# A change to a kernel

A Trainium2 kernel in raw Bass. Each change is traced through the code before it is run; then its result is given, and at the end why.

## The inputs

The reference program's inputs, by name, type and shape:

~~~text
x: float32 [3125, 128]
src: int32 [100000]
dst: int32 [100000]
edge_type_8: int32 [100000]
edge_weight1: float32 [100000, 1]
L0_gnn_W1l: float32 [128, 128]
L0_gnn_b1: float32 [128]
L0_gnn_W1r: float32 [128, 128]
L0_gnn_W2l: float32 [128, 128]
L0_gnn_b2: float32 [128]
L0_gnn_W2r: float32 [128, 128]
L1_gnn_q_w0: float32 [128, 128]
L1_gnn_q_b0: float32 [128]
L1_gnn_k_w0: float32 [128, 128]
L1_gnn_k_b0: float32 [128]
L1_gnn_v_w0: float32 [128, 128]
L1_gnn_v_b0: float32 [128]
L1_gnn_s_w0: float32 [128, 128]
L1_gnn_s_b0: float32 [128]
L1_gnn_q_w1: float32 [128, 128]
L1_gnn_q_b1: float32 [128]
L1_gnn_k_w1: float32 [128, 128]
L1_gnn_k_b1: float32 [128]
L1_gnn_v_w1: float32 [128, 128]
L1_gnn_v_b1: float32 [128]
L1_gnn_s_w1: float32 [128, 128]
L1_gnn_s_b1: float32 [128]
L2_gnn_Wq: float32 [128, 128]
L2_gnn_bq: float32 [128]
L2_gnn_Wk: float32 [128, 128]
L2_gnn_bk: float32 [128]
L2_gnn_Wv: float32 [128, 128]
L2_gnn_bv: float32 [128]
L2_gnn_Wo: float32 [128, 128]
L2_gnn_bo: float32 [128]
L2_gnn_edge_bias: float32 [8, 8]
L2_gnn_W1: float32 [128, 128]
L2_gnn_b1: float32 [128]
L2_gnn_W2: float32 [128, 128]
L2_gnn_b2: float32 [128]
L2_gnn_g1: float32 [128]
L2_gnn_be1: float32 [128]
L2_gnn_g2: float32 [128]
L2_gnn_be2: float32 [128]
L3_gnn_W1: float32 [128, 128]
L3_gnn_b1: float32 [128]
L3_gnn_W2: float32 [128, 128]
L3_gnn_b2: float32 [128]
~~~

## The kernel

This version passes the check below. Parts that the changes do not touch are left out, as marked.

~~~python
from contextlib import ExitStack
import concourse.bass as bass
from concourse import mybir
F32 = mybir.dt.float32
BF16 = mybir.dt.bfloat16
F8 = mybir.dt.float8e4
I32 = mybir.dt.int32
U8 = mybir.dt.uint8
ALU = mybir.AluOpType
ACT = mybir.ActivationFunctionType
AX = mybir.AxisListType
P = 128
N = 3125
E = 100000
D = 128
HEADS = 8
CH = D // HEADS
TYPES = 8
NB = 25
NX = N // NB
NP = P
NODES = NP * NB
EVEN = 112
GROUP = 14
GROUPS = 56
RING = 3
OUT = 2
LOOPS = GROUPS // RING
# ... lines 29 to 34 stand in the diff
CHUNKS = 784
SPANS = GROUPS // SHARE
MOVES = SHARE + 1
STEPS = GROUP * GROUPS
# ... lines 39 to 41 left out
LO = 64
HI = NODES // LO
AW = D + 2 * HEADS
# ... lines 45 to 50 stand in the diff
NEG = -1.0e30
SCALE = CH ** -0.5
EPS = 1e-5
SUM, ATT, MAX = "sum", "att", "max"
KINDS = [SUM, SUM, ATT, ATT, ATT, MAX, MAX]
PASSES = len(KINDS)
# ... lines 57 to 68 left out
def in_stages(phase, after=0):
# ... lines 70 to 74 left out
def out_last(phase, after=0):
# ... lines 76 to 80 left out
def ordered(phase, order, after=0):
# ... lines 82 to 85 left out
def job_plan():
    plan, at, done, by_vector, taken = {}, 0, [], [], {False: 0, True: 0}
# ... lines 88 to 100 left out
def gnn_kernel(nc, A):
    JOB, TAKEN, BY_VECTOR = job_plan()
    MARK = {}
    NORM = {}
    def job_end(name, b):
        first, n = JOB[name, b]
        return TAKEN[first + n - 1]
    ctx = ExitStack()
    with ctx:
        def sb(name, shape, dt=F32):
            return ctx.enter_context(nc.sbuf_tensor(name, shape, dt))
        def sem(name):
            return ctx.enter_context(nc.semaphore(name))
        def dram(name, shape, dt=F32):
            return nc.dram_tensor(name, shape, dt, kind="Internal").ap()
# ... lines 116 to 119 left out
        rows[MAX] = rows[SUM]
        dst_unsorted = dram("dst_unsorted", [EPAD], I32)
# ... lines 122 to 134 stand in the diff
        H = sb("H", [P, NB, D])
        KEEP = sb("KEEP", [P, NB * D])
        src_i = sb("src_i", [P, STEPS], I32)
        dst_i = sb("dst_i", [P, STEPS], I32)
        flags = sb("flags", [P, GROUPS, GROUP + 1])
        bias = sb("bias", [P, STEPS, HEADS])
        W = sb("W", [P, 20, D])
        brow3 = sb("brow3", [3, LINEAR, D], BF16)
        affine = sb("affine", [P, 4, D])
        ebias = sb("ebias", [P, TYPES, HEADS])
        ident = sb("ident", [P, P])
        upper = sb("upper", [HI, HI])
        ones_bf = sb("ones_bf", [3, P], BF16)
        lo_iota = sb("lo_iota", [P, LO])
        lo_iota_i = sb("lo_iota_i", [P, LO], I32)
        part_i = sb("part_i", [P, 1], I32)
        head_i = sb("head_i", [P, 1], I32)
# ... lines 152 to 164 stand in the diff
        chunk_i = sb("chunk_i", [P, SPANS], I32)
        chunk_bit = sb("chunk_bit", [P, 2, SPANS], I32)
# ... lines 167 to 172 left out
        before = sb("before", [P, 1], I32)
# ... lines 174 to 178 left out
        tails = sb("tails", [P, 3, D])
# ... lines 180 to 193 left out
        rinv = sb("rinv", [P, NB])
        rden = sb("rden", [P, NB, HEADS])
# ... lines 196 to 201 stand in the diff
        last_rows = arena[0:NP, 0:NB * AW]
        kvq = arena[0:NP, NB * AW:NB * AW + QBUF * PER_BANK * 3 * D].rearrange(
# ... lines 204 to 217 left out
        other = arena[:, 8 * STEPS:9 * STEPS]
        edges_back = arena[:, 0:4 * STEPS].bitcast(I32).rearrange("p (t c) -> p t c", c=4)
# ... lines 220 to 225 stand in the diff
        GD, GS = GROUP * D, (GROUP + 1) * D
        far_q = {k: (KEEP[:, 0:GD] if k == 4 else H[:, 0:GROUP, :].rearrange("p j f -> p (j f)"))
# ... lines 228 to 232 left out
        typef = work[:, NB * P:NB * P + STEPS]
        type_i = work[:, 6 * STEPS:7 * STEPS].bitcast(I32)
# ... lines 235 to 240 stand in the diff
            return a.rearrange("p (f t) -> p f t", t=GROUP + 1)[:, :, t]
        banks_ps = ctx.enter_context(nc.psum_tensor("banks_ps", [P, 4 * 512], F32))
        bank = [banks_ps[:, b * 512:(b + 1) * 512] for b in range(4)]
# ... lines 244 to 254 stand in the diff
        s_edges = sem("edges_loaded")
        s_weights = sem("weights_loaded")
        s_parts = sem("bias_parts_laid")
        s_const = sem("constants_made")
# ... lines 259 to 261 left out
        s_vec = sem("vec_done")
        s_pe = sem("pe_jobs")
        s_act = sem("act_jobs")
# ... lines 265 to 268 left out
        s_norm = sem("norm_scaled")
        s_table = sem("tables_stored")
# ... lines 271 to 287 left out
        s_store = [sem(f"rows_stored{o}") for o in range(OUT)]
        s_agg = sem("agg_groups")
        s_spread = sem("rows_spread")
        s_att = sem("att_steps")
        s_weigh = sem("weights_exped")
        s_rows = sem("att_rows_laid")
        s_hot = sem("hots_made")
        s_hist = sem("hist_groups")
        s_bias = sem("bias_steps")
        s_off = sem("offsets_summed")
# ... lines 298 to 303 stand in the diff
        s_head = sem("heads_landed")
        s_hexp = sem("head_exps")
        s_patch = sem("heads_stored")
        s_node = [sem(f"node_rows_landed{b}") for b in range(NBLK)]
# ... lines 308 to 315 stand in the diff
            return att_number(k) * (MOVES * SPANS) + g // SHARE * MOVES + 2 + g % SHARE
        def stored(k, g):
            return 16 * (k * (GROUPS // OUT) + g // OUT)
        def scanned(k, g):
            return sum(KINDS[j] != ATT for j in range(k)) * GROUPS + g + 1
        def per_att(k, each):
            return sum(each(j) for j in range(k) if KINDS[j] == ATT) * GROUPS
        A_STEPS = {k: 6 + (k == 4) for k in range(PASSES)}
        B_STEPS = 3
# ... lines 325 to 328 left out
        def after_a(k, g, i):
            first = A_STEPS[k] * g + B_STEPS * (g - 1)
            if isinstance(g, int) and g == 0:
                first = 0
# ... lines 333 to 355 left out
        def table_count(k):
            return 16 * NBLK * sum(KINDS[j] != ATT for j in range(k + 1))
        def kvq_stores(b):
            return 2
        def kvq_count(k, b):
            mine = range(b % QBUF, NBLK, QBUF)
            return 16 * (att_number(k) * sum(kvq_stores(i) for i in mine) + sum(kvq_stores(i) for i in mine if i <= b))
# ... lines 363 to 369 stand in the diff
            done = [0]
            def step(ins, mark=None):
                done[0] += 1
                ins.then_inc(s_vec, 1)
                v.wait_ge(s_vec, done[0])
                if mark:
                    MARK[mark] = done[0]
# ... lines 377 to 385 left out
            def moments(name, src, b):
                b0, b1 = BLOCKS[b]
                for i in range(b0, b1):
                    ins = v.bn_stats(bn_st[0:NP, i, :], src[0:NP, i, :])
                step(ins)
                for i in range(b0, b1):
                    ins = v.bn_aggr(mean_var[0:NP, i, :], bn_st[0:NP, i, :])
# ... lines 393 to 396 left out
            def rectified(src, dst, b):
                for i in range(*BLOCKS[b]):
                    ins = v.tensor_scalar(dst[0:NP, i, :], src[0:NP, i, :], mean_var[0:NP, i, 0:1], 0.0,
# ... lines 400 to 405 left out
            def mapped(name, src, dst, b, row, more, mark=None):
                for i in range(*BLOCKS[b]):
                    ins = v.scalar_tensor_tensor(src[0:NP, i, :], src[0:NP, i, :], mean_var[0:NP, i, 0:1],
# ... lines 409 to 411 left out
                for i in range(*BLOCKS[b]):
                    ins = v.scalar_tensor_tensor(dst[0:NP, i, :], src[0:NP, i, :], rinv[0:NP, i:i + 1], more(i),
                                                 ALU.mult, ALU.add)
                step(ins, mark)
            RANK_FIRST, RANK_EACH = 5, 2 + 3 * (STEPS // SEVERAL)
            def rank_edges():
# ... lines 418 to 439 left out
                first = RANK_FIRST + P * RANK_EACH
# ... lines 441 to 467 left out
            for stage, b in in_stages("start"):
                if stage == 0:
# ... lines 470 to 472 left out
                    moments("h0", XR, b)
# ... lines 474 to 480 stand in the diff
            step(v.tensor_copy(small[:, 0:1], before[:, :]))
# ... lines 482 to 486 left out
            step(v.tensor_scalar(unsorted_i[:, :], flag_ps[:, 301:302], 0.0, None, ALU.is_gt), "order")
            unsorted = v.value_load(unsorted_i[0:1, 0:1], min_val=0, max_val=1)
# ... lines 489 to 495 stand in the diff
            step(v.tensor_tensor(equal[:, 1:STEPS], dstf[:, 1:STEPS], dstf[:, 0:STEPS - 1], ALU.is_equal))
# ... lines 497 to 532 left out
            step(v.tensor_copy(iota_ps, lo_iota[:, :]))
            def plain_group(k, g):
# ... lines 535 to 551 stand in the diff
                                iota_ps[:, 0:width].unsqueeze(1).to_broadcast([P, GROUP, width]),
                                ALU.is_equal).then_inc(s_hot, 1)
            def edge_bias(g, part):
                first = g * GROUP
                g3 = g * 3
                ready(s_bias, g3 + part)
# ... lines 558 to 569 stand in the diff
            def part_a(k, g):
                s, b, first = g % RING, g % 2, g * GROUP
                n = 0
                def chain(ins):
                    nonlocal n
                    n += 1
                    ins.then_inc(s_att, 1)
# ... lines 577 to 597 left out
            def move_on(k, g):
                rows3, span = window[:, g // SHARE % 2, :, :], g // SHARE
                at = window_moved(k, g)
# ... lines 601 to 684 left out
            def finish_setup():
                v.wait_ge(s_far, 1)
                step(v.tensor_scalar(slow_i[:, :], flag_ps[:, 300:301], 0.0, None, ALU.is_gt))
                step(v.tensor_scalar(small[:, 6:7], flag_ps[:, 300:301], 0.0, None, ALU.is_equal))
                step(v.tensor_scalar(late[:, :], work[:, 5 * STEPS:6 * STEPS], 0.0, small[:, 6:7], ALU.is_gt, ALU.mult),
                     "windows")
                step(v.tensor_copy(typef, type_i[:, :]))
                v.wait_ge(s_flagT, 1)
                step(v.tensor_copy(whole[:, :], flag_ps[:, 0:P]))
# ... lines 694 to 705 stand in the diff
                    step(v.tensor_scalar(brow[:, bi[name], :], brow[:, bi[name], :], SCALE, None, ALU.mult))
                parts = brow3[0:1, :, :], brow_low[:, 0, :, :], brow_low[:, 1, :, :]
                rest = brow[:, 0:LINEAR, :]
                for i, part in enumerate(parts):
                    step(v.tensor_copy(part, rest), "biases")
                    if i < 2:
                        step(v.tensor_tensor(brow_rest, rest, part, ALU.subtract))
# ... lines 713 to 725 stand in the diff
                    part_a(k, 0)
                    for g in range(GROUPS):
# ... lines 728 to 736 left out
            def fence_flags():
                step(v.tensor_scalar(flags[:, :, :], flags[:, :, :], -1.0, -NEG, ALU.add, ALU.mult), "fences")
# ... lines 739 to 744 stand in the diff
                step(v.tensor_tensor_scan(end_sb[:, :], hist_tmp[:, :], deg_sb[:, :], 0.0, ALU.mult, ALU.add),
                     "row_totals")
# ... lines 747 to 779 left out
            def projected(k, name, b, n_w):
# ... lines 781 to 786 left out
                for i in range(b0, b1):
                    j = JOB[name, b][0] + i - b0
                    ps = bank[j % 4][0:NP, :]
# ... lines 790 to 911 left out
        def _(act):
# ... lines 913 to 1023 left out
            def run_pass(k):
# ... lines 1025 to 1028 left out
                        near_pass(k)
                    return
# ... lines 1031 to 1047 stand in the diff
                act.wait_ge(s_vec, MARK[f"head_in{k}"])
                act.activation(head_w[:, 1:3, :], head_w[:, 1:3, :], ACT.Exp).then_inc(s_hexp, 1)
# ... lines 1050 to 1056 left out
            act.wait_ge(s_vec, MARK["flags"])
# ... lines 1058 to 1127 left out
        def _(pe):
# ... lines 1129 to 1132 left out
            def turn(name, b, src):
                b0, b1 = BLOCKS[b]
                ps = open_bank(JOB[name, b][0])
                for i in range(b0, b1):
                    ins = pe.transpose(ps[:, (i - b0) * NP:(i - b0 + 1) * NP], src[0:NP, i, 0:D], ident[0:NP, 0:NP])
                ins.then_inc(s_pe, 1)
            def linear(name, b, xt, w_at, xt_name, b_at=None):
                b0, b1 = BLOCKS[b]
                ps = open_bank(JOB[name, b][0])[0:NP, 0:(b1 - b0) * D]
# ... lines 1142 to 1145 left out
                for i in range(b0, b1):
                    ins = pe.matmul(ps[:, (i - b0) * D:(i - b0 + 1) * D], xt[:, i * NP:(i + 1) * NP], W[:, w_at, :],
                                    start=b_at is None, stop=b_at is None or i == b1 - 1)
                ins.then_inc(s_pe, 1)
            def project(name, b, w_at, n_w, xt_name):
                b0, b1 = BLOCKS[b]
                pe.wait_ge(s_act, job_end(xt_name, b))
                for i in range(b0, b1):
                    ps = open_bank(JOB[name, b][0] + i - b0)
                    pe.matmul(ps[0:NP, 0:n_w * D], aT[:, i * NP:(i + 1) * NP], W[:, w_at:w_at + n_w, :],
                              start=True, stop=True).then_inc(s_pe, 1)
            def carry_turns(k):
                n = 3 if KINDS[k] == ATT else 1
                if KINDS[k] == ATT:
                    pe.wait_ge(s_vec, MARK[f"tails{k}"])
# ... lines 1161 to 1173 stand in the diff
                    ins = pe.matmul(hist_ps[0:PAIR * HI, 0:PAIR * LO],
                                    hot_hi[:, g % 2, j:j + PAIR, :].rearrange("p j n -> p (j n)"),
                                    hot_lo[:, g % 2, j:j + PAIR, :].rearrange("p j n -> p (j n)"),
                                    start=False, stop=False, skip_group_check=True)
                ins.then_inc(s_hist, 1)
            def join_pairs():
                pe.wait_ge(s_vec, MARK["pairs"])
                for i in range(PAIR):
# ... lines 1182 to 1188 stand in the diff
                    turn("T_h0", b, H)
            pe.wait_ge(s_vec, MARK["disorder"])
            pe.matmul(flag_ps[:, 301:302], carT[:, 1, :], small[:, 9:10], start=True, stop=True).then_inc(s_order, 1)
            pe.wait_ge(s_vec, MARK["whole"])
            pe.matmul(flag_ps[:, P:2 * P], tails[:, 1, :], ident[:, :], start=True, stop=True)
            pe.matmul(flag_ps[:, 0:P], tails[:, 0, :], ident[:, :], start=True, stop=True).then_inc(s_flagT, 1)
            pe.wait_ge(s_vec, MARK["far"])
# ... lines 1196 to 1203 stand in the diff
            pe.wait_ge(s_vec, MARK["row_totals"])
            pe.matmul(flag_ps[0:HI, 256:257], upper[:, :], end_sb[:, LO - 1:LO], start=True, stop=True)\
                .then_inc(s_off, 1)
            carry_turns(0)
            pe.wait_ge(s_vec, MARK["biases"])
# ... lines 1209 to 1211 left out
            for stage, b in in_stages("sage1"):
                if stage == 0:
                    pe.wait_ge(s_vec, MARK[f"agg0_{b}"])
                    turn("T_agg0", b, node_rows(0))
                elif stage == 1:
                    linear("lin0", b, aT, wi["L0_gnn_W1l"], "T_agg0")
# ... lines 1218 to 1223 stand in the diff
            for stage, b in in_stages("sage2"):
                if stage == 0:
                    pe.wait_ge(s_vec, MARK[f"agg1_{b}"])
# ... lines 1227 to 1229 left out
                elif stage == 4:
                    pe.wait_ge(s_norm, NORM["in2", b])
# ... lines 1232 to 1249 left out
            for stage, b in in_stages("graph"):
                if stage == 0:
                    pe.wait_ge(s_vec, MARK[f"att4_{b}"])
# ... lines 1253 to 1255 left out
                elif stage == 4:
                    pe.wait_ge(s_vec, MARK[f"ffn4_{b}"])
                    turn("T_ffn4", b, T2)
                elif stage == 5:
                    b0, b1 = BLOCKS[b]
                    ps = open_bank(JOB["up4", b][0])
                    pe.wait_ge(s_act, job_end("T_ffn4", b))
                    pe.matmul(ps[:, 0:(b1 - b0) * NP], W[:, wi["L2_gnn_W1"], :], KEEP[:, b0 * NP:b1 * NP],
# ... lines 1264 to 1269 stand in the diff
                    pe.wait_ge(s_vec, MARK[f"z5_{b}"])
# ... lines 1271 to 1276 stand in the diff
                    pe.wait_ge(s_vec, MARK[f"z6_{b}"])
# ... lines 1278 to 1281 left out
        def _(sp):
# ... lines 1283 to 1286 left out
            sp.dma_start(XR[NX:NP, :, :], by_part(A["x"])[0:NP - NX, :, :]).then_inc(s_spare, 16)
# ... lines 1288 to 1301 left out
            for b, (b0, b1) in enumerate(BLOCKS):
                sp.wait_ge(s_norm, NORM["h0", b])
                sp.dma_start(block_of(table[0], b), H[0:NP, b0:b1, :]).then_inc(s_table, 16)
            for i, n in enumerate(W_ORDER):
                sp.dma_start(W[:, i, :], A[n]).then_inc(s_weights, 16)
            for i, n in enumerate(B_ORDER):
                sp.dma_start(brow[:, i, :], A[n].unsqueeze(0)).then_inc(s_weights, 16)
            for i, n in enumerate(AFFINE):
                sp.dma_start(affine[:, i, :], A[n].partition_broadcast(P)).then_inc(s_weights, 16)
# ... lines 1311 to 1313 left out
            sp.dma_start(colb[:, :], A["L2_gnn_b1"].unsqueeze(1), allow_slow_non_contiguous=True)\
                .then_inc(s_weights, 16)
# ... lines 1316 to 1321 stand in the diff
                    else:
# ... lines 1323 to 1328 stand in the diff
                    .then_inc(s_brow, 16)
            def store_kvq(k, name):
                for b, (b0, b1) in enumerate(BLOCKS):
# ... lines 1332 to 1334 left out
                    sp.wait_ge(s_evict, job_end(name, b))
                    sp.dma_start(block_of(table[k], b), rows3[:, :, 0:2 * D]).then_inc(done, 16)
                    sp.dma_start(block_of(qtable[k], b), queries).then_inc(done, 16)
                for b in range(NBLK - QBUF, NBLK):
                    sp.wait_ge(s_kvq[b % QBUF], kvq_count(k, b))
                pairs = bass.AP(qtable[k].tensor, 0, [[CHUNK * D, CHUNKS], [1, QROWS * D]])
                sp.dma_start(qchunks[k], pairs).then_inc(s_chunks, 16)
# ... lines 1342 to 1370 left out
            for b, (b0, b1) in enumerate(BLOCKS):
                sp.wait_ge(s_norm, NORM["h5", b])
                sp.dma_start(block_of(table[5], b), H[0:NP, b0:b1, :]).then_inc(s_table, 16)
# ... lines 1374 to 1376 left out
            for b, (b0, b1) in enumerate(BLOCKS):
                sp.wait_ge(s_vec, MARK[f"result_{b}"])
                for p0, p1 in ((0, EVEN), (EVEN, NX)):
                    sp.dma_start(block_of(A["out"], b)[p0:p1, :, :], XR[p0:p1, b0:b1, :]).then_inc(s_out, 16)
            sp.wait_ge(s_out, 32 * NBLK)
# ... lines 1382 to 1387 stand in the diff
            pool.memset(ident[:, :], 0.0).then_inc(s_zero, 1)
            pool.memset(upper[:, :], 1.0).then_inc(s_zero, 1)
            pool.wait_ge(s_zero, 2)
            pool.affine_select(out=ident[:, :], in_=ident[:, :], compare_op=ALU.not_equal, fill=1.0, base=0,
                               pattern=[[-1, P]], channel_multiplier=1).then_inc(s_const, 1)
            pool.affine_select(out=upper[:, :], in_=upper[:, :], compare_op=ALU.is_gt, fill=0.0, base=0,
                               pattern=[[1, HI]], channel_multiplier=-1).then_inc(s_const, 1)
# ... lines 1395 to 1410 left out
            def run_pass(k):
# ... lines 1412 to 1414 left out
                else:
                    pool.wait_ge(s_table, table_count(k))
                if KINDS[k] != ATT:
# ... lines 1418 to 1424 stand in the diff
                with pool.If(slow > 0):
# ... lines 1426 to 1432 left out
                with pool.Else():
                    for g in range(GROUPS):
                        s, first = g % RING, g * GROUP
# ... lines 1436 to 1460 left out
            def place_edges():
                first, each = 5, 2 + 3 * (STEPS // SEVERAL)
# ... lines 1463 to 1465 left out
                with pool.Fori(1, P) as j:
                    pool.wait_ge(s_rank, j * each + first)
# ... lines 1468 to 1475 left out
                by_place = sorted_edges.rearrange("(p t) c -> p t c", t=STEPS)
# ... lines 1477 to 1483 stand in the diff
                place_edges()
            run_pass(0)
            fetch_nodes(0)
            pool.wait_ge(s_vec, MARK["windows"])
# ... lines 1488 to 1509 left out
~~~

## The check

Each version is built for the chip and then run in the instruction-level simulator with its race detector on. The run must end, and the outputs must be finite and agree with the reference within bounds. A version can fail by a data race, a semaphore race, a deadlock, NaN or inf, wrong values, a read of memory that it has not written, or a refusal by the build. The simulator fills memory that was never written with NaN and refuses most reads of bytes that still belong to an earlier tile.

## Change 1, to the kernel above

~~~diff
--- before.py
+++ after.py
@@ -29,6 +29,11 @@
 SPAN = GROUP
 SEVERAL = 28
 PAIR = 2
+PIECES = 5
+PICKS = {0: 2, 1: 3, 5: 3, 6: 3}
+PICK_FROM = 2
+KEPT = 3
+MADE = {0: [0, 1], 1: [2]}
 SHARE = 4
 CHUNK = 4
 QROWS = 2 * CHUNK
@@ -45,6 +50,7 @@
 PER_BANK = 4
 BLOCKS = [(b, min(b + PER_BANK, NB)) for b in range(0, NB, PER_BANK)]
 NBLK = len(BLOCKS)
+PIECE = NB // PIECES
 QBUF = 3
 LINEAR = 6
 BIASES = 17
@@ -122,13 +128,15 @@
         sorted_edges = dram("sorted_edges", [EPAD, 4], I32)
         node_info = dram("node_info", [2, HI * LO])
         bias_rows = dram("bias_rows", [BIASES * D])
+        kept_hots = dram("kept_hots", [(GROUPS - PICK_FROM) * KEPT, P, NB * P], F8)
         WINDOW_AT = RING * GROUP * 2 * D
         arena = sb("arena", [P, WINDOW_AT + 2 * QROWS * D])
         ring = arena[:, 0:RING * GROUP * 2 * D].rearrange("p (s j w) -> p s j w", s=RING, j=GROUP)
         window = arena[:, WINDOW_AT:WINDOW_AT + 2 * QROWS * D].rearrange("p (s r f) -> p s r f", s=2, r=QROWS)
         ring_plain = arena[:, 0:RING * GROUP * D].rearrange("p (s j w) -> p s j w", s=RING, j=GROUP)
         outs = sb("outs", [P, OUT * GROUP * AW])
-        out_plain = outs[:, 0:OUT * GROUP * D].rearrange("p (s j w) -> p s j w", s=OUT, j=GROUP)
+        out_plain = outs[:, 0:GROUP * D].rearrange("p (j w) -> p j w", j=GROUP)
+        sums_plain = outs[:, GROUP * D:(2 * GROUP + 1) * D]
         out_att = outs[:, :].rearrange("p (s j w) -> p s j w", s=OUT, j=GROUP)
         work = sb("work", [P, 8192])
         XR = sb("XR", [P, NB, D])
@@ -152,13 +160,20 @@
         zero_bf = sb("zero_bf", [P, PAIR * LO], BF16)
         bias_row = sb("bias_row", [P, 4 * D])
         near_idx = sb("near_idx", [P, RING, 2, GROUP], I32)
-        LO_AT = RING * GROUP * D
-        HI_AT = LO_AT + GROUP * LO
-        hot_lo = arena[:, LO_AT:HI_AT].bitcast(BF16).rearrange("p (b j n) -> p b j n", b=2, j=GROUP)
-        hot_hi = arena[:, HI_AT:HI_AT + GROUP * HI].bitcast(BF16).rearrange("p (b j n) -> p b j n", b=2, j=GROUP)
-        DECAY_AT, SUMS_AT = HI_AT + GROUP * HI, HI_AT + GROUP * HI + (GROUP + 1) * D
-        decay_plain = arena[:, DECAY_AT:SUMS_AT]
-        sums_plain = arena[:, SUMS_AT:SUMS_AT + (GROUP + 1) * D]
+        DECAY_AT = RING * GROUP * D
+        decay_plain = arena[:, DECAY_AT:DECAY_AT + (GROUP + 1) * D]
+        SOURCE_AT = DECAY_AT + (GROUP + 1) * D
+        pick_src = arena[:, SOURCE_AT:SOURCE_AT + 2 * P].rearrange("p (u n) -> p u n", u=2)
+        pick_tile = arena[:, SOURCE_AT + 2 * P:SOURCE_AT + 4 * P].bitcast(BF16).rearrange(
+            "p (b u e) -> p b u e", b=2, u=2)
+        TABLE_AT = WINDOW_AT + 2 * QROWS * D - 3 * NB * D // 2
+        parts3 = arena[:, TABLE_AT:TABLE_AT + 3 * NB * D // 2].bitcast(BF16).rearrange(
+            "p (a i f) -> p a i f", a=3, f=D)
+        h_flat = H[:, :, :].rearrange("p i f -> p (i f)")
+        tile_no = h_flat[:, 0:NB * P // 2].bitcast(BF16).rearrange("p (i e) -> p i e", e=P)
+        hot_small = h_flat[:, NB * P // 2:NB * P].bitcast(F8).rearrange("p (u n) -> p u n", u=2)
+        tile_base = sb("tile_base", [P, 1])
+        first_i = sb("first_i", [P, 1], I32)
         late = sb("late", [P, STEPS], U8)
         next_on = sb("next_on", [P, GROUPS], U8)
         chunk_on = sb("chunk_on", [P, 2, SPANS], U8)
@@ -196,6 +211,8 @@
         UA = sb("UA", [P, 2, 2, HEADS, GROUP + 1])
         MLS = sb("MLS", [P, RING, 2, HEADS, GROUP + 1])
         MS, LS = MLS[:, :, 0, :, :], MLS[:, :, 1, :, :]
+        hot_hi = MLS[:, :, :, :, :].rearrange("p s a h t -> p (s a h t)")[:, 0:GROUP * HI].bitcast(BF16).rearrange(
+            "p (b j n) -> p b j n", b=2, j=GROUP)
         fences = sb("fences", [P, 2, HEADS, GROUP + 1])
         DE = sb("DE", [P, 2, 2, HEADS, GROUP])
         LD = sb("LD", [P, 2, HEADS, GROUP + 1])
@@ -220,6 +237,8 @@
         MORE_AT = NB * P + STEPS + GROUP * TYPES * (1 + HEADS)
         bias_flat = bias[:, :, :].rearrange("p t h -> p (t h)")
         brow = bias_flat[0:1, NB * P:NB * P + 17 * D].rearrange("p (i f) -> p i f", f=D)
+        ROWS_AT = NB * P + 17 * D
+        hot_lo = bias_flat[:, ROWS_AT:ROWS_AT + GROUP * LO].bitcast(BF16).rearrange("p (b j n) -> p b j n", b=2, j=GROUP)
         LOW_AT = NB * P + STEPS
         brow_low = work[0:1, LOW_AT:LOW_AT + LINEAR * D].bitcast(BF16).rearrange("p (a i f) -> p a i f", a=2, f=D)
         brow_rest = work[0:1, LOW_AT + LINEAR * D:LOW_AT + 2 * LINEAR * D].rearrange("p (i f) -> p i f", f=D)
@@ -235,6 +254,17 @@
         hot_ty = work[:, NB * P + STEPS:NB * P + STEPS + GROUP * TYPES].rearrange("p (j k) -> p j k", k=TYPES)
         bias_k = work[:, NB * P + STEPS + GROUP * TYPES:MORE_AT].rearrange(
             "p (j h k) -> p j h k", k=TYPES, h=HEADS)
+        left = {k: (bias_flat if k == 0 else work)[:, 0:NB * D].rearrange("p (i f) -> p i f", f=D) for k in PICKS}
+        HOT = NB * P // 2
+        made_at = {(0, 0, 0): (bias_flat, 0), (0, 1, 0): (bias_flat, HOT),
+                   (0, 0, 1): (work, 2 * STEPS), (0, 1, 1): (work, LOW_AT + 17 * D),
+                   (1, 2, 0): (work, MORE_AT), (1, 2, 1): (work, MORE_AT + HOT)}
+        hot_made = {key: a[:, at:at + HOT].bitcast(BF16).rearrange("p (i e) -> p i e", e=P)
+                    for key, (a, at) in made_at.items()}
+        KEPT_AT = NB * P // 4
+        def kept_flat(k, b):
+            n = len(kept(k))
+            return work[:, b * n * KEPT_AT:(b + 1) * n * KEPT_AT].bitcast(F8).rearrange("p (u n) -> p u n", u=n)
         def by_edge(a):
             return a.rearrange("p (f t) -> p t f", t=GROUP + 1)[:, 1:GROUP + 1, :]
         def column(a, t):
@@ -244,11 +274,12 @@
         pair_ps = ctx.enter_context(nc.psum_tensor("pair_ps", [P, 4 * 512], F32))
         hist_ps, flag_ps = pair_ps[:, 0:512], pair_ps[:, 512:1024]
         iota_ps = flag_ps[:, 384:384 + LO]
-        ebias_ps = flag_ps[:, 448:448 + HEADS * TYPES].rearrange("p (h k) -> p h k", k=TYPES)
         cin_ps, cout_ps = pair_ps[:, 1024:1536], pair_ps[:, 1536:2048]
         msg = banks_ps[:, 0:GS]
         prod = pair_ps[:, 0:GD].rearrange("p (j f) -> p j f", j=GROUP)
         next_q = pair_ps[:, GD:GS]
+        pick_bank = [ps[:, 0:3 * D].rearrange("p (a f) -> p a f", a=3) for ps in (cin_ps, cout_ps, hist_ps)]
+        source_ps = {k: flag_ps[:, 0:len(units) * P].rearrange("p (u e) -> p u e", e=P) for k, units in MADE.items()}
         LA = banks_ps[:, GS:GS + HEADS * (GROUP + 1)].rearrange("p (h t) -> p h t", h=HEADS)
         s_x = [sem(f"x_loaded{b}") for b in range(NBLK)]
         s_spare = sem("spare_rows_filled")
@@ -298,6 +329,15 @@
         s_info = sem("node_info_stored")
         s_infold = sem("node_info_loaded")
         s_kvq = [sem(f"kvq_stored{i}") for i in range(QBUF)]
+        s_col = sem("pick_sources_laid")
+        s_across = sem("pick_sources_turned")
+        s_tile = sem("pick_tiles_numbered")
+        s_onehot = sem("pick_onehots_made")
+        s_small = sem("pick_onehots_narrowed")
+        s_kept = sem("pick_onehots_stored")
+        s_back8 = [sem(f"pick_onehots_loaded{b}") for b in range(2)]
+        s_pick = sem("rows_picked")
+        s_whole = sem("picked_rows_whole")
         s_cin = sem("carry_turned")
         s_cexp = sem("carry_exps")
         s_cout = sem("carry_turned_back")
@@ -308,8 +348,30 @@
         s_out = sem("output_stored")
         def uses(s, g=GROUPS):
             return len(range(s, g, RING))
+        def picks(k, g):
+            return PICKS[k] if k in PICKS and g >= PICK_FROM else 0
+        def made(k):
+            return MADE.get(k, [])
+        def kept(k):
+            return {1: [0, 1], 5: [0, 1, 2], 6: [0, 1, 2]}.get(k, [])
+        def step_of(u):
+            return GROUP - 1 - u
+        def pick_number(k, g, u):
+            return (GROUPS - PICK_FROM) * sum(PICKS[j] for j in PICKS if j < k) + (g - PICK_FROM) * PICKS[k] + u
+        def made_group(k, g):
+            return (GROUPS - PICK_FROM) * sum(bool(made(j)) for j in range(k)) + g - PICK_FROM
+        def made_number(k, g, i):
+            return (GROUPS - PICK_FROM) * sum(len(made(j)) for j in range(k)) + (g - PICK_FROM) * len(made(k)) + i
+        def loads(k, g):
+            return 16 * ((GROUPS - PICK_FROM) // 2 * sum(bool(kept(j)) for j in range(k)) + (g - PICK_FROM) // 2 + 1)
+        land_count = {}
+        so_far = [0] * RING
+        for pass_k in range(PASSES):
+            for group in range(GROUPS):
+                so_far[group % RING] += 16 * (GROUP - picks(pass_k, group))
+                land_count[pass_k, group] = so_far[group % RING]
         def landed(k, g):
-            return 16 * GROUP * (k * uses(g % RING) + uses(g % RING, g) + 1)
+            return land_count[k, g]
         def window_landed(k, span):
             return 16 * (att_number(k) * (SPANS // 2) + span // 2 + 1)
         def window_moved(k, g):
@@ -363,7 +425,7 @@
         def node_count(k, b):
             return 16 * (BLOCKS[b][1] - BLOCKS[b][0]) * (k + 1)
         def slot_out(k, g):
-            return (out_att if KINDS[k] == ATT else out_plain)[:, g % OUT, :, :]
+            return out_att[:, g % OUT, :, :] if KINDS[k] == ATT else out_plain
         block = ctx.enter_context(nc.Block())
         @block.vector
         def _(v):
@@ -474,7 +536,7 @@
                     rectified(XR, H, b)
                 elif stage == 1:
                     inverse_root("h0", b)
-            v.wait_ge(s_const, 4)
+            v.wait_ge(s_const, 5)
             v.wait_ge(s_edges, 16 * 9)
             v.wait_ge(s_before, 32)
             step(v.tensor_copy(dstf, dst_i[:, :]))
@@ -489,7 +551,7 @@
             with v.If(unsorted > 0):
                 rank_edges()
             step(v.tensor_copy(dstf, dst_i[:, :]), "ordered")
-            step(v.memset(out_plain[:, OUT - 1, GROUP - 1, :], 0.0))
+            step(v.tensor_copy(tile_base[:, :], first_i[:, :]))
             step(v.memset(window, 0.0))
             step(v.memset(zero_bf[:, :], 0.0))
             step(v.memset(equal[:, 0:1], 0.0))
@@ -535,17 +597,54 @@
                 ops = (ALU.mult, ALU.add) if KINDS[k] == SUM else (ALU.add, ALU.max)
                 v.wait_ge(s_spread, scanned(k, g))
                 v.tensor_tensor_scan(sums_plain, decay_plain, msg, 0.0, *ops).then_inc(s_agg, 1)
+                if PICK_FROM <= g + 1 < GROUPS:
+                    whole_rows(k, g + 1)
                 if k == 0:
                     hots(g, 0)
                     hots(g, 1)
                 if k == 1:
                     for part in range(3):
                         edge_bias(g, part)
+                if made(k) and g + 3 < GROUPS:
+                    one_hots(k, g + 3)
+            def whole_rows(k, g):
+                for u in range(PICKS[k]):
+                    v.wait_ge(s_pick, pick_number(k, g, u) + 1)
+                    v.tensor_reduce(ring_plain[:, g % RING, step_of(u), :], pick_bank[u].rearrange("p a f -> p f a"),
+                                    AX.X, ALU.add).then_inc(s_whole, 1)
+            def one_hots(k, g):
+                v.wait_ge(s_tile, made_group(k, g) + 1)
+                if g - 2 >= PICK_FROM:
+                    v.wait_ge(s_small, made_number(k, g - 2, len(made(k)) - 1) + 1)
+                for i, u in enumerate(made(k)):
+                    for piece in range(PIECES):
+                        t0, t1 = piece * PIECE, (piece + 1) * PIECE
+                        ins = v.tensor_tensor(hot_made[k, u, g % 2][:, t0:t1, :],
+                                              pick_tile[:, g % 2, len(made(k)) - 1 - i, :].unsqueeze(1).to_broadcast([P, PIECE, P]),
+                                              tile_no[:, t0:t1, :], ALU.is_equal)
+                    ins.then_inc(s_onehot, 1)
+            def take_apart(k):
+                if k in (0, 5):
+                    v.wait_ge(s_norm, NBLK if k == 0 else 4 * NBLK)
+                else:
+                    v.wait_ge(s_act, job_end("lin0" if k == 1 else "lin5", NBLK - 1))
+                rest = left[k]
+                step(v.tensor_copy(parts3[:, 0, :, :], H[:, :, :]))
+                step(v.tensor_tensor(rest, H[:, :, :], parts3[:, 0, :, :], ALU.subtract))
+                step(v.tensor_copy(parts3[:, 1, :, :], rest))
+                step(v.tensor_tensor(rest, rest, parts3[:, 1, :, :], ALU.subtract))
+                step(v.tensor_copy(parts3[:, 2, :, :], rest), f"parts{k}")
+                if made(k):
+                    v.wait_ge(s_table, table_count(k))
+                    v.wait_ge(s_act, job_end(f"T_h{k}", NBLK - 1))
+                    step(v.tensor_copy(tile_no, lo_iota[:, 1:NB + 1].unsqueeze(2).to_broadcast([P, NB, P])))
+                    one_hots(k, PICK_FROM)
             def hots(g, part):
                 b = g % 2
                 first = g * GROUP
                 if part == 0:
                     ready(s_hist, g)
+                    v.wait_ge(s_across, made_group(0, min(g + 3, GROUPS - 1)) + 1)
                 hot, width = ((hot_lo, LO), (hot_hi, HI))[part]
                 v.tensor_tensor(hot[:, b, :, :],
                                 lohi[:, part, first:first + GROUP].unsqueeze(2).to_broadcast([P, GROUP, width]),
@@ -558,12 +657,12 @@
                 if part == 0:
                     v.tensor_tensor(hot_ty[:, :, :],
                                     typef[:, first:first + GROUP].unsqueeze(2).to_broadcast([P, GROUP, TYPES]),
-                                    iota_ps[:, 0:TYPES].unsqueeze(1).to_broadcast([P, GROUP, TYPES]),
+                                    lo_iota[:, 0:TYPES].unsqueeze(1).to_broadcast([P, GROUP, TYPES]),
                                     ALU.is_equal).then_inc(s_bias, 1)
                 elif part == 1:
                     v.tensor_tensor(bias_k,
                                     hot_ty.unsqueeze(2).to_broadcast([P, GROUP, HEADS, TYPES]),
-                                    ebias_ps.unsqueeze(1).to_broadcast([P, GROUP, HEADS, TYPES]),
+                                    ebias[:, :, :].rearrange("p k h -> p h k").unsqueeze(1).to_broadcast([P, GROUP, HEADS, TYPES]),
                                     ALU.mult).then_inc(s_bias, 1)
                 else:
                     v.tensor_reduce(bias[:, first:first + GROUP, :], bias_k, AX.X, ALU.add).then_inc(s_bias, 1)
@@ -694,12 +793,10 @@
                 step(v.tensor_copy(contT[:, :], flag_ps[:, P:2 * P]))
                 step(v.tensor_scalar(contF[:, :], contT[:, :], -1.0, -NEG, ALU.add, ALU.mult))
                 step(v.tensor_scalar(fenceT[:, :], whole[:, :], -1.0, -NEG, ALU.add, ALU.mult))
-                step(v.memset(MLS[:, :, :, :, :], 0.0))
                 step(v.memset(LD[:, :, :, :], 0.0))
                 step(v.memset(ones_bf[:, :], 1.0))
             def prepare_weights():
                 v.wait_ge(s_weights, 16 * N_WEIGHTS)
-                step(v.tensor_copy(ebias_ps, ebias[:, :, :].rearrange("p k h -> p h k")))
                 for name in ("L1_gnn_q_w0", "L1_gnn_q_w1", "L2_gnn_Wq"):
                     step(v.tensor_scalar(W[:, wi[name], :], W[:, wi[name], :], SCALE, None, ALU.mult))
                 for name in ("L1_gnn_q_b0", "L1_gnn_q_b1", "L2_gnn_bq"):
@@ -713,13 +810,16 @@
                         rest = brow_rest
             def run_pass(k):
                 if KINDS[k] != ATT:
+                    if k == 0:
+                        finish_setup()
+                    take_apart(k)
                     for g in range(GROUPS):
-                        if k == 0 and g == GROUPS // 2:
-                            finish_setup()
                         if k == 0 and g == GROUPS * 3 // 4:
                             prepare_weights()
                         plain_group(k, g)
                     v.wait_ge(s_agg, scanned(k, GROUPS - 1))
+                    if made(k):
+                        v.wait_ge(s_kept, 16 * (made_group(k, GROUPS - 1) + 1))
                 else:
                     v.wait_ge(s_begun, att_number(k) + 1)
                     move_on(k, 0)
@@ -739,6 +839,7 @@
             def degrees():
                 v.wait_ge(s_hist, GROUPS + 2)
                 step(v.tensor_copy(hist_pairs[:, :], hist_ps[0:PAIR * HI, 0:PAIR * LO]), "pairs")
+                step(v.memset(MLS[:, :, :, :, :], 0.0))
                 v.wait_ge(s_hist, GROUPS + 3)
                 step(v.tensor_copy(deg_sb[:, :], hist_ps[0:HI, 256:256 + LO]))
                 step(v.memset(hist_tmp[:, :], 1.0))
@@ -1031,17 +1132,52 @@
                 act.wait_ge(s_act, job_end({0: "T_h0", 1: "T_h1", 5: "up4", 6: "lin5"}[k], NBLK - 1))
                 if k == 5:
                     act.wait_ge(s_evict, job_end("down4", NBLK - 1))
+                if made(k):
+                    lay_sources(k, PICK_FROM)
+                    number_tiles(k, PICK_FROM)
+                    lay_sources(k, PICK_FROM + 1)
                 for g in range(GROUPS + 1):
                     if g:
-                        act.wait_ge(s_agg, scanned(k, g - 1))
-                        act.wait_ge(s_store[(g - 1) % OUT], stored(k, g - 1))
-                        act.copy(out_plain[:, (g - 1) % OUT, :, :], by_edge(sums_plain)).then_inc(s_rows, 1)
+                        lay_sums(k, g - 1)
                     if g < GROUPS:
                         act.copy(decay_plain.rearrange("p (f t) -> p f t", t=GROUP + 1),
                                  flags[:, g, :].unsqueeze(1).to_broadcast([P, D, GROUP + 1]))
                         act.wait_ge(s_land[g % RING], landed(k, g))
+                        if picks(k, g):
+                            act.wait_ge(s_whole, pick_number(k, g, PICKS[k] - 1) + 1)
                         act.copy(by_edge(msg), ring_plain[:, g % RING, :, :])
-                        act.copy(column(msg, 0), column(sums_plain, GROUP) if g else zero_bf[:, 0:D])                            .then_inc(s_spread, 1)
+                        act.copy(column(msg, 0), column(sums_plain, GROUP) if g else zero_bf[:, 0:D])\
+                            .then_inc(s_spread, 1)
+                        if made(k) and PICK_FROM <= g + 2 < GROUPS:
+                            narrow(k, g + 2)
+                        if made(k) and g + 3 < GROUPS:
+                            number_tiles(k, g + 3)
+                        if made(k) and g + 4 < GROUPS:
+                            lay_sources(k, g + 4)
+            def lay_sums(k, g):
+                act.wait_ge(s_agg, scanned(k, g))
+                if g:
+                    act.wait_ge(s_store[(g - 1) % OUT], stored(k, g - 1) + 16)
+                elif k:
+                    for o in range(OUT):
+                        act.wait_ge(s_store[o], stored(k, 0))
+                act.copy(out_plain, by_edge(sums_plain)).then_inc(s_rows, 1)
+            def lay_sources(k, g):
+                first, n = g * GROUP + step_of(made(k)[-1]), len(made(k))
+                act.copy(pick_src[:, 0:n, :], src_i[:, first:first + n].unsqueeze(2).to_broadcast([P, n, P]))\
+                    .then_inc(s_col, 1)
+            def number_tiles(k, g):
+                n = len(made(k))
+                act.wait_ge(s_across, made_group(k, g) + 1)
+                act.activation(pick_tile[:, g % 2, 0:n, :], source_ps[k], ACT.Relu, bias=tile_base[:, 0:1])\
+                    .then_inc(s_tile, 1)
+            def narrow(k, g):
+                for i, u in enumerate(made(k)):
+                    act.wait_ge(s_onehot, made_number(k, g, i) + 1)
+                    if i == 0 and made_group(k, g):
+                        act.wait_ge(s_kept, 16 * made_group(k, g))
+                    act.copy(hot_small[:, i, :], hot_made[k, u, g % 2].rearrange("p i e -> p (i e)"), saturate=False)\
+                        .then_inc(s_small, 1)
             def carry_exps(k):
                 act.wait_ge(s_vec, MARK[f"carry_in{k}"])
                 act.activation(carE[:, :, :], carE[:, :, :], ACT.Exp).then_inc(s_cexp, 1)
@@ -1161,13 +1297,45 @@
                 else:
                     pe.wait_ge(s_rows, rows_base[k] + GROUPS)
                 for i in range(n):
-                    src = tails[:, i, :] if KINDS[k] == ATT else out_plain[:, OUT - 1, GROUP - 1, :]
+                    src = tails[:, i, :] if KINDS[k] == ATT else out_plain[:, GROUP - 1, :]
                     ins = pe.transpose(cin_ps[:, i * P:(i + 1) * P], src, ident[:, :])
                 ins.then_inc(s_cin, 1)
                 pe.wait_ge(s_vec, MARK[f"carry{k}"])
                 for i in range(n):
                     ins = pe.transpose(cout_ps[:, i * P:(i + 1) * P], tails[:, i, :], ident[:, :])
                 ins.then_inc(s_cout, 1)
+            def across(k, g):
+                pe.wait_ge(s_col, made_group(k, g) + 1)
+                for i in range(len(made(k))):
+                    ins = pe.matmul(source_ps[k][:, i, :], pick_src[:, i, :], ident[:, :], start=True, stop=True)
+                ins.then_inc(s_across, 1)
+            def pick(k, g):
+                for u in range(PICKS[k]):
+                    if u in kept(k):
+                        if u == 0:
+                            pe.wait_ge(s_back8[g % 2], loads(k, g))
+                        hot = kept_flat(k, g % 2)[:, u, :].rearrange("p (i e) -> p i e", e=P)
+                    else:
+                        pe.wait_ge(s_onehot, made_number(k, g, made(k).index(u)) + 1)
+                        hot = hot_made[k, u, g % 2]
+                    if g > PICK_FROM:
+                        pe.wait_ge(s_whole, pick_number(k, g - 1, u) + 1)
+                    for t in range(NB):
+                        ins = pe.matmul(pick_bank[u], hot[:, t, :], parts3[:, :, t, :],
+                                        start=t == 0, stop=t == NB - 1)
+                    ins.then_inc(s_pick, 1)
+            def pick_rows(k):
+                pe.wait_ge(s_vec, MARK[f"parts{k}"])
+                if made(k):
+                    across(k, PICK_FROM)
+                    across(k, PICK_FROM + 1)
+                for g in range(GROUPS):
+                    if PICK_FROM <= g + 2 < GROUPS:
+                        pick(k, g + 2)
+                    if k == 0:
+                        count_degrees(g)
+                    if made(k) and g + 4 < GROUPS:
+                        across(k, g + 4)
             def count_degrees(g):
                 pe.wait_ge(s_hot, (g + 1) * 2)
                 for j in range(0, GROUP, PAIR):
@@ -1182,7 +1350,7 @@
                     ins = pe.matmul(hist_ps[0:HI, 256:256 + LO], ident[0:PAIR * HI, i * HI:(i + 1) * HI],
                                     hist_pairs[:, i * LO:(i + 1) * LO], start=i == 0, stop=i == PAIR - 1)
                 ins.then_inc(s_hist, 1)
-            pe.wait_ge(s_const, 6)
+            pe.wait_ge(s_const, 7)
             for stage, b in in_stages("start"):
                 if stage == 2:
                     pe.wait_ge(s_norm, NORM["h0", b])
@@ -1196,8 +1364,7 @@
             pe.matmul(flag_ps[:, 300:301], carT[:, 1, :], small[:, 5:6], start=True, stop=True).then_inc(s_far, 1)
             pe.matmul(hist_ps[0:PAIR * HI, 0:PAIR * LO], zero_bf[:, 0:PAIR * HI], zero_bf[:, :], start=True, stop=False,
                       skip_group_check=True).then_inc(s_hist, 1)
-            for g in range(GROUPS):
-                count_degrees(g)
+            pick_rows(0)
             pe.matmul(hist_ps[0:PAIR * HI, 0:PAIR * LO], zero_bf[:, 0:PAIR * HI], zero_bf[:, :], start=False, stop=True,
                       skip_group_check=True).then_inc(s_hist, 1)
             join_pairs()
@@ -1218,6 +1385,7 @@
                 else:
                     pe.wait_ge(s_act, job_end("lin0", b))
                     turn("T_h1", b, H)
+            pick_rows(1)
             carry_turns(1)
             for _, b in in_stages("right1"):
                 linear("xw1", b, KEEP, wi["L0_gnn_W2r"], "T_h1", bi["L0_gnn_b2"])
@@ -1264,6 +1432,7 @@
                               start=True, stop=True).then_inc(s_pe, 1)
                 elif stage == 6:
                     linear("down4", b, aT, wi["L2_gnn_W2"], "up4", bi["L2_gnn_b2"])
+            pick_rows(5)
             carry_turns(5)
             for stage, b in in_stages("gin1"):
                 if stage == 0:
@@ -1271,6 +1440,7 @@
                     turn("T_z5", b, node_rows(5))
                 else:
                     linear("lin5", b, aT, wi["L3_gnn_W1"], "T_z5", bi["L3_gnn_b1"])
+            pick_rows(6)
             carry_turns(6)
             for stage, b in in_stages("gin2"):
                 if stage == 0:
@@ -1316,6 +1486,11 @@
             def store_rows(k):
                 w = AW if KINDS[k] == ATT else D
                 dst = rows[KINDS[k]].rearrange("(p t) f -> p (t f)", t=STEPS)
+                if kept(k):
+                    sp.wait_ge(s_kept, 16 * made_group(1 if k == 1 else 2, PICK_FROM))
+                    sp.wait_ge(s_vec, MARK[f"parts{k}"])
+                    load_kept(k, PICK_FROM)
+                    load_kept(k, PICK_FROM + 1)
                 for g in range(GROUPS):
                     if KINDS[k] == ATT:
                         sp.wait_ge(s_rows, rows_base[k] + 2 * (g + 1))
@@ -1323,6 +1498,21 @@
                         sp.wait_ge(s_rows, rows_base[k] + g + 1)
                     sp.dma_start(dst[:, g * (GROUP * w):(g + 1) * (GROUP * w)],
                                  slot_out(k, g).rearrange("p j f -> p (j f)")).then_inc(s_store[g % OUT], 16)
+                    if made(k) and PICK_FROM <= g + 2 < GROUPS:
+                        keep(k, g + 2)
+                    if kept(k) and PICK_FROM + 2 <= g + 3 < GROUPS:
+                        sp.wait_ge(s_pick, pick_number(k, g + 1, len(kept(k)) - 1) + 1)
+                        load_kept(k, g + 3)
+            def keep(k, g):
+                n, first = len(made(k)), (g - PICK_FROM) * KEPT + made(k)[0]
+                sp.wait_ge(s_small, made_number(k, g, n - 1) + 1)
+                sp.dma_start(kept_hots[first:first + n].rearrange("u p n -> p u n"), hot_small[:, 0:n, :])\
+                    .then_inc(s_kept, 16)
+            def load_kept(k, g):
+                first = (g - PICK_FROM) * KEPT
+                sp.dma_start(kept_flat(k, g % 2),
+                             kept_hots[first:first + len(kept(k))].rearrange("u p n -> p u n"))\
+                    .then_inc(s_back8[g % 2], 16)
             def spread_biases(k):
                 first, n = bi[FIRST_BIAS[k]], 3 + (k != 4)
                 sp.dma_start(bias_row[:, 0:n * D], bias_rows[first * D:(first + n) * D].partition_broadcast(P))\
@@ -1382,6 +1572,7 @@
         @block.gpsimd
         def _(pool):
             pool.iota(lo_iota_i[:, :], [[1, LO]], base=0, channel_multiplier=0).then_inc(s_const, 1)
+            pool.iota(first_i[:, :], [[0, 1]], base=1, channel_multiplier=-NB).then_inc(s_const, 1)
             pool.iota(part_i[:, :], [[0, 1]], base=-1, channel_multiplier=STEPS).then_inc(s_const, 1)
             pool.iota(column_no_i, [[1, STEPS]], base=0, channel_multiplier=0).then_inc(s_const, 1)
             pool.iota(part_less_i, [[1, P]], base=0, channel_multiplier=-1).then_inc(s_const, 1)
@@ -1418,7 +1609,7 @@
                     for g in range(GROUPS):
                         if g >= RING:
                             pool.wait_ge(s_spread, scanned(k, g - RING))
-                        for j in range(GROUP):
+                        for j in range(GROUP - picks(k, g)):
                             fetch(ring_plain[:, g % RING, j, :], table[k], src_i[:, g * GROUP + j:g * GROUP + j + 1],
                                   s_land[g % RING])
                     return
@@ -1477,7 +1668,7 @@
                 pool.dma_start(edges_back, by_place).then_inc(s_back, 16)
                 pool.dma_start(before[1:P, :], by_place[0:P - 1, STEPS - 1, 1:2], allow_slow_non_contiguous=True)\
                     .then_inc(s_back, 16)
-            pool.wait_ge(s_const, 6)
+            pool.wait_ge(s_const, 7)
             pool.wait_ge(s_vec, MARK["order"])
             unsorted = pool.value_load(unsorted_i[0:1, 0:1], min_val=0, max_val=1)
             with pool.If(unsorted > 0):
~~~

### Trace

1. Hunks in order.
- Constants: PIECES=5 (PIECE=5), PICKS, PICK_FROM=2, KEPT=3, MADE.
- DRAM `kept_hots`. `out_plain` becomes one buffer in `outs`, and `sums_plain` moves into `outs`.
- Arena: decay, `pick_src`, `pick_tile`, `parts3`. `tile_no` and `hot_small` lie over `H`. `tile_base` and `first_i` are new.
- `hot_hi` moves to MLS, `hot_lo` to the tail of `bias`. `left`, `hot_made` and `kept_flat` lie in `bias` and `work`.
- PSUM: `pick_bank` on cin, cout and hist; `source_ps` in the flag bank; `ebias_ps` goes.
- Ten semaphores for picking, `land_count`, and s_const 4→5 and 6→7.
- Vector: `whole_rows`, `one_hots`, `take_apart`, an extra wait in `hots`, `finish_setup` moved early, MLS memset moved late.
- ACT: `lay_sums`, `lay_sources`, `number_tiles`, `narrow`. PE: `across`, `pick`, `pick_rows`. SP: `keep`, `load_kept`. Pool: fewer fetches.

2. Arena sums. WINDOW_AT=10752, arena 12800. Decay 5376..7296, `pick_src` ..7552, `pick_tile` ..7808 (256 words = 512 bf16). `parts3` starts at 12800-4800=8000. These are disjoint. `parts3` covers the zeroed window; it leaves pairs of finite bf16, which read as finite fp32. kvq ends at 3600+4608=8208 and overlaps `parts3`, but kvq belongs to attention passes, before or after the plain ones.

3. `outs` has 4032 columns: `out_plain` 0..1792, sums 1792..3712. Fits. `hot_hi` needs 14*50=700 of MLS's 720. `hot_lo` runs 3200+2176=5376 to 6272, exactly the end of `bias`.

4. `work`: (0,0,1) 1568..3168; typef 3200..3984; bias parts 3984..5520; (0,1,1) 6160..7760. In pass 1 MORE_AT=4992, then 6592, then 8192: fits exactly. kept buffers in pass 1 use 0..3200; in passes 5 and 6 they use 0..4800. Loads there wait on `parts{k}`, the last use of `left[k]`. Where `lohi` and `aT` lie is left out.

5. Values. `first_i` = 1-25p, so Relu(src+1-25p) lies in 1..25 only on the owning partition. `tile_no` holds 1..25. bf16 rounding of values up to 3200 cannot bring one down to 25. For pass 0, `lay_sources` starts at step 12, so index 0 is u=1 and index 1 is u=0; `one_hots` uses `len(made(k)) - 1 - i`, which matches. Pass 1 takes step 11 alone, u=2. Three bf16 parts rebuild the fp32 value well within a tolerance.

6. Does `tile_no` destroy a live H? `take_apart` first waits `s_table` and the ACT eviction of `T_h{k}`, so both the table stores and the PE transposes are over. `hot_small` reads by SP end under the wait `16 * (made_group(k, GROUPS - 1) + 1)` on s_kept at the pass end, before lin evictions rewrite H. Passes 5 and 6 make nothing and keep H whole.

7. Start-up of pass 0. Vector: parts0, then one_hots(2) waits s_tile 1. ACT: lay(2), number(2) waits s_across 1, lay(3). PE: waits parts0, across(2), across(3). No cycle. Trip 0: narrow(2) needs one-hots of 2 (made already), number(3), lay(4). Vector: scan 0, hots(0) waits s_across 2 (given), one_hots(3) waits s_tile 2. PE: pick(2), count 0, across(4).

8. Middle trip g=10. ACT: lay_sums(9), msg waits for whole(10), narrow(12), number(13), lay(14). Vector: scan 10, whole_rows(11) needs pick(11), which PE issued in trip 9 after count 8. hots(10) needs across(13), PE trip 9. one_hots(13) overwrites slot 1, last read by pick(11), just waited for through s_pick, and by narrow(11), waited for through s_small. Last trips: g+3, g+4 stop below 56, and `min(g + 3, GROUPS - 1)` caps the wait at 54. It progresses.

9. Narrowing: narrow(13) waits s_kept for group 12, whose store SP issues after s_rows of group 10, laid by `lay_sums(10)` at the start of the same ACT trip 11. No cycle. Only one store is in flight, so s_kept is unambiguous.

10. Flag bank: PE across writes it, vector reads `iota_ps` in it. across(g+4) follows `count_degrees(g)`, which waits s_hot (g+1)*2; hots(g) waits across(g+3). The two alternate, which closes PE against vector. ACT's read in number(g+3) is ordered before across(g+4) by s_col from the following `lay_sources`, ACT being a strict FIFO.

11. Can ACT's number(g+3) read coincide with vector's hots(g) read of the same bank? Nothing orders them. The Trainium skill's PSUM page says that ScalarE and VectorE reads of one bank × quadrant at once collide, reads included. The bytes differ and neither is a write. Whether the check reports a read-read pair is not stated. This remains the main risk.

12. Kept loads: pass 1 first waits s_kept 16*54=864, passes 5 and 6 16*108. `loads`: 27 per slot per pass. load(g+3) waits s_pick of group g+1, the last reader of that slot. PE reads u=0,1 there in pass 1, and u=0,1,2 in passes 5 and 6, after s_back8. Rows written in pass 1 have index 2, rows read 0 and 1: disjoint.

13. Out buffer: lay_sums(g) waits `stored(k,g-1)+16`, exactly the store of g-1. At g=0, both stores' counts of earlier passes are awaited. The single buffer holds. scan(g) overwrites sums after s_spread(g), whose copy follows lay_sums(g-1) on ACT.

14. Ring: whole_rows(g+1) writes slot (g+1)%3, last read by spread(g-2), behind the awaited s_spread(g). `land_count` subtracts the picks as Pool does with `GROUP - picks(k, g)`. For g=2, k=0: 12 fetches plus 2 picked rows at steps 12 and 13.

15. Pick banks: cin and cout in pass 0, leaving hist to the open accumulation; hist only joins from pass 1, after degrees are copied out. Each group of 25 matmuls opens with start and writes 384 columns. The next pick into a bank waits s_whole.

16. Moved work: finish_setup reads flag columns 0..256 before `parts0`, and across writes them after it. MLS memset comes after "pairs", so PE has finished with `hot_hi`. `ebias` is read after s_weights was waited for in pass 0. s_const: five iotas precede the affine selects, seven increments in all.

17. Legality: `hot` in fp8 against bf16 `parts3` mixes two narrow dtypes; no page forbids it. The `saturate=False` argument cannot be judged. s_norm `4 * NBLK` before pass 5 fits norms h0, in2, one before pass 4, and h5; those lines are left out.

18. Weighing: no cycle, no overwritten live byte and no wrong count was found. The riskiest new access is across into the flag bank beside `iota_ps`, closed by the `s_across` wait in `hots` and the s_hot wait in `count_degrees`. What is left is the ACT/vector read pair and the mixed dtypes. A pass is forecast.

Verdict before the run: it passes the check (chance of passing: 73 in 100).

### Result

The version failed with a data race.

~~~text
PsumBankConflict: PSUM bank conflict (core 0): Activation READ(pair_ps) and the earlier DVE READ(pair_ps) both use PSUM bank 5, partitions 0-31, and nothing orders them: the earlier instruction is DVE instruction #166 and engine Activation is only synchronized with DVE instructions through #163.
Prior Instruction I-507 : DVE TensorTensor out=[dt.bfloat16@MLS_set:[[1440, 128], [1, 700]]] in=[dt.float32@work_set+784:[[8192, 128], [1, 14], [0, 50]], dt.float32@pair_ps_set+896:[[2048, 128], [0, 14], [1, 50]]] op=AluOpType.is_equal  update:S[hots_made]++1
Current Instruction I-9942 : ACT Activation wait:S[pick_sources_turned]>=2 out=[dt.bfloat16@arena_set+15360:[[25600, 128], [1, 256]]] in=[dt.float32@pair_ps_set+512:[[2048, 128], [1, 256]], dt.float32@tile_base_set:[[1, 128], [1, 1]], 1, 0] func=ActivationFunctionType.Relu  update:S[pick_tiles_numbered]++1
~~~

## Trying a fix

Step 11 found this: Activation's `number_tiles` reads `source_ps` at `pair_ps_set+512`, while the DVE `hots` read takes `iota_ps` at `pair_ps_set+896`, both in bank 5. `hots` must read `lo_iota` in SBUF, as `edge_bias` now does, which removes the clash without tying the engines together.

~~~diff
--- before.py
+++ after.py
@@ -649,5 +649,5 @@
                 v.tensor_tensor(hot[:, b, :, :],
                                 lohi[:, part, first:first + GROUP].unsqueeze(2).to_broadcast([P, GROUP, width]),
-                                iota_ps[:, 0:width].unsqueeze(1).to_broadcast([P, GROUP, width]),
+                                lo_iota[:, 0:width].unsqueeze(1).to_broadcast([P, GROUP, width]),
                                 ALU.is_equal).then_inc(s_hot, 1)
             def edge_bias(g, part):
~~~

No printed vector access to the flag bank is then left inside the plain passes; `across` and `number_tiles` keep their own handshake. `lo_iota` holds the same numbers, in its own tensor, and both inputs start at partition 0. No semaphore count or space total moves. The remaining risk is a fault hidden behind the first: the fp8 with bf16 matmul, the buffers over `work` and `bias`, or lines left out. Chance of passing: 77 in 100.

The patched version passed the check.

The pass bears out the cause: with `hots` reading `lo_iota`, the DVE read of bank 5 beside `number_tiles` is gone, though the patched version was not run on a chip. It adds no wait and gives up no part of the change. The forecast's "inside the plain passes" is too wide: `finish_setup` still reads `flag_ps` within `run_pass(0)`, before the first `across`. The copy into `iota_ps` now has no printed reader, and the `s_across` wait in `hots` no longer guards a bank; both could likely go.

## Why change 1 failed

The deciding rule is on the Trainium skill's PSUM page and in the message: two engines may not touch one bank × quadrant together, two reads included. On a chip, overlap in time raises `PSUM_COLLISION` and mostly corrupts reads. The original kernel's `hots` read the same bank, but these ACT reads did not exist.

The trace in hindsight. Step 11 reached the exact pair, wrote "Nothing orders them", and then discounted it: "Whether the check reports a read-read pair is not stated". The run reports this PSUM bank conflict as a data race, and the very PSUM page that step cited includes reads against reads, so different bytes and absence of a write were no excuse. Comparing the two `s_across` waits at g=0, both for 2, would have shown one release for both readers.

Step 10 ordered PE against each reader but never the readers against each other. The two waits that step 18 names do order `across` against the `iota_ps` read, but `across` was not the riskiest new access. That was the ACT read, and step 18 left its unordered pair, met at trip 0, as a residual risk.

Step 16 is also slightly off: `finish_setup` reads flag column 300 besides columns 0..256. That read too comes before `parts0`, which PE awaits before the first `across`, so it does no harm; its being in another column of the bank would not be enough. The mixed fp8 and bf16 operands feared in steps 17 and 18 did not stop the patched version.

To carry over. When a change makes one engine read or write a PSUM bank and quadrant that another engine also reads or writes, look for waits that order the two accesses with each other, directly or through a third engine, or move one of them out of that bank and quadrant. Two waits for the same TensorE increment do not order them, and different columns or the absence of a write do not excuse the pair.
